# A change to a kernel

A Trainium2 kernel in raw Bass. Each change is traced through the code before it is run; then its result is given, and at the end why.

## The inputs

From the reference program:

~~~python
kernel_name = 'mk_flamingo_gated_d2_seqx_r8_1b9f37'
~~~

The reference program's inputs, by name, type and shape:

~~~text
x: float32 [16, 128, 256]
ctx_1024: float32 [16, 128, 128]
mask_BxS2_bf1: bool [16, 128]
g_xattn: float32 [2]
g_ffn: float32 [2]
L0_xattn_Wq: float32 [256, 2048]
L0_xattn_Wk: float32 [128, 2048]
L0_xattn_Wv: float32 [128, 2048]
L0_xattn_Wo: float32 [2048, 256]
L0_xattn_gq: float32 [128]
L0_xattn_gk: float32 [128]
L0_ffn_gate_W_packed: int32 [2048, 128]
L0_ffn_gate_scales: float32 [2048, 8]
L0_ffn_up_W_packed: int32 [2048, 128]
L0_ffn_up_scales: float32 [2048, 8]
L0_ffn_down_W_packed: int32 [256, 1024]
L0_ffn_down_scales: float32 [256, 64]
L1_xattn_Wq: float32 [256, 2048]
L1_xattn_Wk: float32 [128, 1024]
L1_xattn_Wv: float32 [128, 1024]
L1_xattn_Wo: float32 [2048, 256]
L1_ffn_W_router: float32 [8, 256]
L1_ffn_W_sgate: float32 [1, 256]
L1_ffn_Ws_gate_up: float32 [256, 1408]
L1_ffn_Ws_down: float32 [704, 256]
L1_ffn_We_gate_up: float32 [8, 256, 352]
L1_ffn_We_down: float32 [8, 176, 256]
~~~

## The kernel

This version passes the check below. Parts that the changes do not touch are left out, as marked.

~~~python
from contextlib import ExitStack
import concourse.bass as bass
from concourse import mybir
F32 = mybir.dt.float32
F32R = mybir.dt.float32r
I32 = mybir.dt.int32
U8 = mybir.dt.uint8
F8 = mybir.dt.float8e3
ALU = mybir.AluOpType
ACT = mybir.ActivationFunctionType
AX = mybir.AxisListType
P = 128
B = 16
D = 256
KD = D // P
H = 16
GB = 4
G = B // GB
N = GB * P
QH = 4
NQ = H // QH
EPS = 1e-5
MASKED = -float(2 ** 100)
SKV = 8
I_SH, I_MOE, E = 704, 176, 8
REST = I_SH % P
FULL = I_SH - REST
NF0 = 2048
def f32(ap):
    return ap.bitcast(F32)
class Core:
    def __init__(self, nc, ctx):
        self.nc, self.ctx = nc, ctx
        self.x = self.sb("x_sb", [P, B, D])
        self.ident = self.sb("ident", [P, P])
        self.gates = self.sb("gates", [P, 4])
        self.half = self.sb("half", [P, 16])
        self.bn, self.mv, self.rstd = self.sb("bn", [P, GB, 6]), self.sb("mv", [P, 7, GB]), self.sb("rstd", [P, GB])
        self.bank = [ctx.enter_context(nc.psum_tensor(f"bank{i}", [P, N], F32)) for i in range(8)]
        self.sems = []
        self.x_loaded = self.sem("x_loaded_first"), self.sem("x_loaded_rest")
    def sem(self, name):
        self.sems.append(self.nc.alloc_semaphore(name))
        return self.sems[-1]
    def recycle_semaphores(self, kept):
        self.nc.clear_and_free_semaphores([s for s in self.sems if s not in kept])
        self.sems = list(kept)
        self.nc.all_engine_barrier()
    def sb(self, name, shape, dt=F32):
        return self.ctx.enter_context(self.nc.sbuf_tensor(name, shape, dt))
    def two_views(self, name, shape, ctx):
        offset = (self.nc.sbuf_base + 31) // 32 * 32
        rounded = ctx.enter_context(self.nc.sbuf_tensor(f"{name}_lo", shape, F32R))
        return self.nc.alloc_sbuf_tensor_at(f"{name}_raw", shape, F32, offset=offset), rounded
def three_pass(nc, out, w, x, start, stop):
    nc.tensor.matmul(out, w[0], x[0], start=start, stop=False)
    nc.tensor.matmul(out, w[0], x[1], start=False, stop=False)
    return nc.tensor.matmul(out, w[1], x[0], start=False, stop=stop)
class TokenNorm:
    def __init__(self, nc, core, name, tiles=None):
        self.nc, self.core = nc, core
        self.bn, self.mv, self.rstd = tiles or (core.bn, core.mv, core.rstd)
        self.stats_ready, self.halves_ready, self.moments_ready, self.rstd_ready = self.sems = [
            core.sem(f"{n}_{name}") for n in ("stats_ready", "halves_ready", "moments_ready", "rstd_ready")]
    def statistics(self, dve, m):
        for b in range(GB):
            self.batch_statistics(m, b)
        self.moments(dve, m)
    def batch_statistics(self, m, b):
        self.nc.vector.bn_stats(self.bn[:, b, :], flat(self.core.x[:, bass.ds(m * GB + b, 1), :])).then_inc(self.stats_ready, 1)
# ... lines 71 to 83 left out
    def root(self, pool, m):
        pool.wait_ge(self.moments_ready, m + 1)
        self.nc.gpsimd.tensor_tensor(self.rstd[:, :], self.mv[:, 1, :], self.core.half[:, 0:GB], ALU.pow).then_inc(self.rstd_ready, 1)
    def normalise(self, dve, m, xn, ready):
        for b in range(GB):
            self.normalise_batch(dve, m, b, xn, ready)
    def normalise_batch(self, dve, m, b, xn, ready):
        if b == 0:
            dve.wait_ge(self.rstd_ready, m + 1)
        last = self.nc.vector.tensor_scalar(xn[:, b, :], flat(self.core.x[:, bass.ds(m * GB + b, 1), :]), self.mv[:, 0, b:b + 1],
                                            self.rstd[:, b:b + 1], ALU.subtract, ALU.mult)
        if b == GB - 1:
            last.then_inc(ready, 1)
def credit(name):
    return {"k_summed": 2, "pc_ready": 1, "out_read": 1}.get(name, 0)
def flat(ap):
    return ap.rearrange("p a b -> p (a b)")
class EarlyWeights:
    def __init__(self, nc, core, offset, a):
        def at(name, shape, first):
            return nc.alloc_sbuf_tensor_at(name, shape, F32, offset=offset + 4 * first)
        self.v, self.k, self.o = at("v_early", [P, SKV * P], 0), at("k_early", [P, SKV * P], SKV * P), at("o_early", [P, H, D], 2 * SKV * P)
        self.ctx = at("ctx_early", [P, B, P], 2 * SKV * P + H * D)
        self.loaded = {n: core.sem(f"{n}_early_loaded") for n in "vkoc"}
        self.a = a
    def load(self, sp):
        a = self.a
        sp.dma_start(self.v[:, :], a["L1_xattn_Wv"]).then_inc(self.loaded["v"], 16)
        sp.dma_start(self.k[:, :], a["L1_xattn_Wk"]).then_inc(self.loaded["k"], 16)
        sp.dma_start(self.ctx[:, :, :], a["ctx_1024"].rearrange("b s c -> s b c")).then_inc(self.loaded["c"], 16)
        sp.dma_start(self.o[:, :, :], a["L1_xattn_Wo"].rearrange("(h d) e -> d h e", d=P)).then_inc(self.loaded["o"], 16)
def prepare_attention(nc, core, layer, Wq, Wk, Wv, Wo, w, a, early, norm):
# ... lines 116 to 120 left out
    with ExitStack() as ctx:
        def sb(name, shape, dt=F32):
            return ctx.enter_context(nc.sbuf_tensor(f"{name}_p{layer}", shape, dt))
        def sem(name):
            return core.sem(f"{name}_p{layer}")
# ... lines 126 to 149 left out
        def is_product(n):
            return units[n][0] in ("vo", "m")
        def before(n):
            return sum(is_product(k) == is_product(n) for k in range(n))
# ... lines 154 to 177 left out
                def _(pool):
                    nc.gpsimd.memset(core.ident[:, :], 0.0).then_inc(zeroed, 1)
                    nc.gpsimd.memset(core.half[:, :], -0.5).then_inc(made, 1)
                    pool.wait_ge(zeroed, 1)
                    nc.gpsimd.affine_select(out=core.ident[:, :], in_=core.ident[:, :], compare_op=ALU.not_equal,
                                            fill=1.0, base=0, pattern=[[-1, P]], channel_multiplier=1).then_inc(ident_made, 1)
                    pool.wait_ge(made, 1)
                    pool.wait_ge(raw_hi, 2)
                    nc.gpsimd.tensor_tensor(w["q"][1][:, 1, :], q_raw[:, 1, :], f32(w["q"][0][:, 1, :]), ALU.subtract)
            else:
                @block.gpsimd
                def _(pool):
                    norm.root(pool, 0)
# ... lines 191 to 229 left out
            def target(kind, i, part):
                if kind == "vo":
                    return flat(w["vo"][part][:, 2 * i:2 * i + 2, :])
                return w["q"][part].rearrange("p k (h c) -> p h k c", c=P)[:, 2 * i:2 * i + 2, :, :]
            def bank_view(n, kind):
                return core.bank[n % 8][:, :].rearrange("p (h k c) -> p h k c", h=2, k=KD) if kind == "m" else core.bank[n % 8][:, :]
# ... lines 236 to 290 left out
    order = []
# ... lines 292 to 309 left out
    order = []
    def heads(names, i, k):
        group, j = divmod(k + i // GB - 1, NQ)
        if k + i // GB < G * NQ:
            order.extend((group, name, i % GB, j + 1) for name in names.split())
    def project(i, k):
        group, j = divmod(k - 1, NQ)
        if k < G * NQ:
            order.extend((group, name, i, j) for name in ("Q", "Qc"))
    def beside(words, g, routed):
        for word in words.split():
            name, i = word[:-1], int(word[-1])
            if name in ROUTE:
                if routed >= 0:
                    order.append((routed + 1, name, i, NQ - 1))
            elif name in NEXT:
                if g + 1 < G:
                    order.append((g, name, i, NQ - 1))
            elif g:
                order.append((g - 1, name, i, NQ))
# ... lines 330 to 366 left out
ROUTE = ("SR", "NA", "NM", "NB", "NX", "RT", "RL", "RS", "RQ", "RK", "PL", "SC")
NEXT = ("LNA", "LNB", "LA", "LM", "LB", "X", "CT", "CM", "CN")
PROJ = ("K", "Kc", "Kq", "Kr", "KN", "KH", "KT", "KTc", "Q", "Qc", "Qv", "Qq", "Qr", "Qp", "QT", "QTc")
RING = ("X", "CT", "K", "Q", "KT", "QT", "SR", "NX", "RT", "RK", "XF")
DRAINED = {"Kc": "K", "Qc": "Q", "Qv": "Q", "KTc": "KT", "QTc": "QT", "RL": "RT", "PL": "RK"}
def orders_of():
    def each(j, *names):
        return [(name, i, j) for i in range(4) for name in names]
# ... lines 375 to 391 left out
def attention(nc, core, layer, w, a, gate_up, norm, norm_after, packed, router):
    L = layer
    ctx_dram = a["ctx_1024"]
    with ExitStack() as ctx:
        def sb(name, shape, dt=F32):
            return ctx.enter_context(nc.sbuf_tensor(f"{name}_a{L}", shape, dt))
        def pair(name, shape):
            return [sb(f"{name}_{p}", shape, F32R) for p in ("hi", "lo")]
        sems = {}
        def sem(name):
            if name not in sems:
                sems[name] = core.sem(f"{name}_a{L}")
            return sems[name]
# ... lines 405 to 433 left out
        def out_of(b):
            return out_bank[b // 2][:, b % 2 * D:(b % 2 + 1) * D]
        def quads(g, j):
            return g * NQ + j
        def nth(per, m, i):
            return m * per + (i + 1)
        def round_of(name, g, j):
            if name in PROJ:
                return quads(g, j + 1)
            if name in NEXT:
                return g + 1
            if name in ROUTE:
                return max(g - 1, 0)
            if name == "E":
                return g
            return quads(g, j)
# ... lines 450 to 466 left out
        def walk(emit):
            if L == 0:
                for s in orders["start"]:
                    emit("start", -1, *s)
                with emit.engine.Fori(0, G - 1) as g:
                    for s in orders["body"]:
                        emit("body", g, *s)
                for s in orders["last"]:
                    emit("last", G - 1, *s)
            else:
                for g, *s in flat_order:
                    emit("flat", g, *s)
        def bank_of(part, g, name, i, j):
            fill = (DRAINED.get(name, name), i, j)
            if L == 0:
                return proj_bank[rings[part][1][fill]] if fill in rings[part][1] else None
            return proj_bank[flat_ring.index((g, *fill)) % 2] if (g, *fill) in flat_ring else None
# ... lines 484 to 486 left out
                def load(g):
                    src = ctx_dram[bass.ds(g * GB, GB)].rearrange("b s c -> s b c")
                    sp.dma_start(ctx_raw[:, :, :], src).then_inc(sem("ctx_loaded"), 16)
# ... lines 490 to 799 left out
def flamingo(nc, a, out):
    with ExitStack() as whole:
# ... lines 802 to 804 left out
        for layer in range(2):
# ... lines 806 to 809 left out
            else:
                whole.enter_context(nc.sbuf_tensor("router_space", [P, ROUTER_SPACE // 4], F32))
                router = Router(nc, core, a, shared_space)
            home = (nc.sbuf_base + 31) // 32 * 32
            with ExitStack() as ctx:
                def pair(name, shape):
                    return [ctx.enter_context(nc.sbuf_tensor(f"{name}_{p}{layer}", shape, F32R)) for p in ("hi", "lo")]
                def sb(name, shape, dt=F32):
                    return ctx.enter_context(nc.sbuf_tensor(f"{name}{layer}", shape, dt))
# ... lines 819 to 841 left out
class PackedWeights:
    BLOCK = 32
    CODE_BITS = 0xB8 - 256 << 24
    W = 3 * P
    def __init__(self, nc, core, a, offset):
        self.nc, self.a = nc, a
        def at(name, shape, dt=F32):
            tile = nc.alloc_sbuf_tensor_at(f"{name}_dq", shape, dt, offset=self.end)
            self.end += 4 * int(shape[1] if len(shape) == 2 else shape[1] * shape[2] * shape[3])
            return tile
        self.end = offset
        self.words = at("words", [P, NF0 // P, 3, P], I32)
        self.scale_raw = at("scale_raw", [P, 3 * P])
        self.scale = at("scale", [P, NF0 // P, 3, 8])
        self.loaded = core.sem("packed_loaded")
    def load(self, sp):
        a = self.a
        def rows(v):
            return v.rearrange("(t p) c -> p t c", p=P)
        for m, name in enumerate(("gate", "up")):
            sp.dma_start(self.words[:, :, m, :], rows(a[f"L0_ffn_{name}_W_packed"])).then_inc(self.loaded, 16)
            sp.dma_start(self.scale_raw[:, m * P:(m + 1) * P].rearrange("p (t c) -> p t c", c=8), rows(a[f"L0_ffn_{name}_scales"])).then_inc(self.loaded, 16)
        for e in range(KD):
            sp.dma_start(self.words[:, :, 2, e * (P // 2):(e + 1) * (P // 2)],
                         a["L0_ffn_down_W_packed"][e * P:(e + 1) * P].rearrange("p (t c) -> p t c", c=P // 2)).then_inc(self.loaded, 16)
        sp.dma_start(self.scale_raw[:, 2 * P:3 * P].rearrange("p (e c) -> p e c", e=KD),
                     a["L0_ffn_down_scales"].rearrange("(e p) c -> p e c", p=P)).then_inc(self.loaded, 16)
    LOADS = 7
# ... lines 870 to 873 left out
        def at(name, shape, *kinds):
            tiles = [nc.alloc_sbuf_tensor_at(f"{name}_{view}", shape, dt, offset=self.end) for view, dt in kinds]
            self.end += 4 * shape[1] * shape[2]
            return tiles
# ... lines 878 to 885 left out
    def load(self, dma, a):
        shared = a["L1_ffn_Ws_gate_up"].rearrange("(k c) n -> c k n", c=P)
        for half in range(2):
            dma.dma_start(self.ws_raw[:, :, half * FULL:(half + 1) * FULL], shared[:, :, half * I_SH:half * I_SH + FULL]).then_inc(self.loaded, 16)
            dma.dma_start(self.ws_raw[:, :, 2 * FULL + half * REST:2 * FULL + (half + 1) * REST],
                          shared[:, :, half * I_SH + FULL:(half + 1) * I_SH]).then_inc(self.loaded, 16)
        for k in range(KD):
            dma.dma_start(self.we_raw[:, k, :].rearrange("p (e n) -> p e n", e=E),
                          a["L1_ffn_We_gate_up"][:, k * P:(k + 1) * P, :].rearrange("e c n -> c e n")).then_inc(self.loaded, 16)
    def columns(self, i):
        return [slice(2 * FULL, 2 * I_SH)] if i == SLOTS - 1 else [slice(half * FULL + i * P, half * FULL + (i + 1) * P) for half in range(2)]
    def xt_of(self, part, k, m):
        return self.xt[part][:, m, k * N:(k + 1) * N]
    def transpose_tokens(self, m, k, bank):
        for b in range(GB):
            last = self.nc.tensor.transpose(bank[:, b * P:(b + 1) * P], self.router.pay[:, m * GB + b, k * P:(k + 1) * P], self.core.ident[:, :])
        last.then_inc(self.filled, 1)
    def tokens_hi(self, act, m, k, bank):
        act.wait_ge(self.filled, 2 * m + k + 1)
        self.nc.scalar.activation(self.xt_of(0, k, m), bank[:, :], ACT.Copy).then_inc(self.x_hi_ready, 1)
    def tokens_lo(self, dve, m, k, bank):
        dve.wait_ge(self.x_hi_ready, 2 * m + k + 1)
        self.nc.vector.tensor_tensor(self.xt_of(1, k, m), bank[:, :], f32(self.xt_of(0, k, m)), ALU.subtract).then_inc(self.released, 1)
    def weights_hi(self, act, i):
        if i == 0:
            act.wait_ge(self.loaded, 16 * 6)
        for cols in self.columns(i):
            self.nc.scalar.activation(self.ws[0][:, :, cols], self.ws_raw[:, :, cols], ACT.Copy).then_inc(self.ws_hi, 1)
    def weights_lo(self, dve, i):
        for half, cols in enumerate(self.columns(i)):
            dve.wait_ge(self.ws_hi, 2 * i + half + 1)
            last = self.nc.vector.tensor_tensor(self.ws[1][:, :, cols], self.ws_raw[:, :, cols], f32(self.ws[0][:, :, cols]), ALU.subtract)
        last.then_inc(self.ws_split, 1)
def feed_forward(nc, core, early, norm, packed):
    NT = NF0 // P
    LAG = 2
    with ExitStack() as ctx:
        def sb(name, shape, dt=F32):
            return ctx.enter_context(nc.sbuf_tensor(f"{name}_f0", shape, dt))
        def pair(name, shape):
            return [sb(f"{name}_{p}", shape, F32R) for p in ("hi", "lo")]
        sems = {}
        def sem(name):
            if name not in sems:
                sems[name] = core.sem(f"{name}_f0")
            return sems[name]
# ... lines 932 to 936 left out
        def xt_of(part, k, m):
            return xt[part][:, bass.ds((m * KD + k) * N, N)]
# ... lines 939 to 946 left out
        def out_of(b):
            return out_bank[b // 2][:, b % 2 * D:(b % 2 + 1) * D]
        ahead = {3: ["LNA 0"], 5: ["LNB 0"], 7: ["X 0", "X 1"]}
        late = {10: ["LNA 0"], 12: ["LNB 0"], 14: ["X 0", "X 1"]}
        def steps(*words, groups=0):
            return [(word.split()[0], int(word.split()[1]), groups) for word in words]
        def dequantised(i):
            return steps(*([f"CO {i + 4}"] if i + 4 < NT else []), *([f"VA {i + 3}"] if i + 3 < NT else []),
                         *([f"DG {i + 2}", f"DD {i + 2}"] if i + 2 < NT else []))
        def group_order(finish, prepare):
            rest = ["FLUSH 0"] + [f"D {i}" for i in range(NT - LAG, NT)]
            order = []
            for i in range(NT):
                order += steps(f"GU {i}") + (steps(*rest, groups=-1) if finish and i == 0 else [])
                order += steps("E 1", groups=-1) if finish and i == 1 else []
                order += steps(f"A {i}")
                order += steps("E 0", groups=-1) if finish and i == 0 else []
                order += [] if finish else dequantised(i)
                order += steps(f"D {i - LAG}") if i >= LAG else []
                order += steps(*(ahead if finish else late).get(i, []), groups=1) if prepare else []
            return order + (steps(*rest, "E 0", "E 1") if not prepare else [])
        start = steps("SC 0", "CO 0", "VA 0", "LNB 0", "CO 1", "VA 1", "X 0", "X 1", "DG 0", "DD 0", "CO 2", "DG 1", "DD 1", "VA 2", "CO 3") + group_order(False, True)
        orders = {"start": start, "body": group_order(True, True), "last": group_order(True, False)}
        per = {"X": 2, "DG": NT, "DD": NT}
# ... lines 971 to 973 left out
        for part, order in orders.items():
# ... lines 975 to 978 left out
        def nth(n, m, i):
            return m * n + (i + 1)
        def walk(emit):
            for s in orders["start"]:
                emit("start", 0, *s)
            with emit.engine.Fori(1, G - 1) as g:
                for s in orders["body"]:
                    emit("body", g, *s)
            for s in orders["last"]:
                emit("last", G - 1, *s)
        def wait_past(engine, semaphore, count):
            if not isinstance(count, int) or count > 0:
                engine.wait_ge(semaphore, count)
        with nc.Block() as block:
            @block.sync
            def _(sp):
                sp.wait_ge(sem("value_ready"), 2 * NT)
                early.load(sp)
            @block.tensor
            def _(pe):
                def bank_free(part, g, step):
                    ring, slots = rings[part]
                    k = ring.index(step)
                    if k >= 2 or part != "start":
                        before, gb = (ring, g) if k >= 2 else (rings["body"][0], g - 1)
                        n, i, groups = before[k - 2]
                        pe.wait_ge(released[n], nth(per[n], gb + groups, i))
                    return misc[slots[step]]
# ... lines 1007 to 1052 left out
                def split_hi(m, i):
                    act.wait_ge(sem("up_read"), m * NT + i + 1)
                    nc.scalar.activation(hs[0][:, i % (LAG + 1), :], hid[:, i % 2, :], ACT.Copy).then_inc(sem("h_hi_ready"), 1)
# ... lines 1056 to 1079 left out
                def split_lo(m, i):
                    dve.wait_ge(sem("h_hi_ready"), m * NT + i + 1)
                    s = i % (LAG + 1)
                    nc.vector.tensor_tensor(hs[1][:, s, :], hid[:, i % 2, :], f32(hs[0][:, s, :]), ALU.subtract).then_inc(sem("h_ready"), 1)
# ... lines 1084 to 1155 left out
REGION = 17 * P
TILES = (2 * B * P + E * (P - 1)) // P
PAY = D + 2
SLOTS = 6
DUP = 64
TAIL = I_MOE - P
STACK = DUP + TAIL
TOGETHER = 3
NF = E + 1
ROUTER_SPACE = 33792
class Router:
    def __init__(self, nc, core, a, offset):
        self.nc, self.core, self.a, self.end = nc, core, a, offset
        def at(name, shape, dt=F32):
            size = 4
            for n in shape[1:]:
                size *= n
            tile = nc.alloc_sbuf_tensor_at(f"{name}_r", shape, dt, offset=self.end)
            self.end += (size + 31) // 32 * 32
            return tile
        def sem(name):
            return core.sem(f"{name}_r")
        self.pay_space = offset
        self.pay = at("pay", [P, B, PAY])
        self.before, self.ones = at("before", [P, P], F32R), at("ones", [P, P], F32R)
# ... lines 1181 to 1198 left out
        self.rows_in = nc.dram_tensor("rows_in", (E * REGION, PAY), F32, kind="Internal").ap()
# ... lines 1200 to 1204 left out
        self.places_ready, self.rows_sent, self.router_step = sem("places_ready"), sem("rows_sent"), sem("router_step")
        self.steps = 0
    def load(self, sp):
        sp.dma_start(self.raw[0:1, :], self.a["L1_ffn_W_sgate"]).then_inc(self.loaded, 16)
        sp.dma_start(self.raw[1:NF, :], self.a["L1_ffn_W_router"]).then_inc(self.loaded, 16)
    def tensor_step(self, pe, name, m, i, bank):
        nc = self.nc
        if name == "SR":
            pe.wait_ge(self.loaded, 32)
            for k in range(KD):
                last = nc.tensor.transpose(bank[:, k * NF:(k + 1) * NF], self.raw[0:NF, k * P:(k + 1) * P], self.core.ident[0:NF, 0:NF])
        elif name == "NX":
            if i == 0:
                pe.wait_ge(self.normed, m + 1)
            for b in range(GB):
                last = nc.tensor.transpose(bank[:, b * P:(b + 1) * P], self.pay[:, m * GB + b, i * P:(i + 1) * P], self.core.ident[:, :])
        elif name == "RT":
            if m == 0:
                pe.wait_ge(self.released["SR"], 1)
            pe.wait_ge(self.released["NX"], 2 * m + 2)
            for b in range(GB):
                for k in range(KD):
                    last = nc.tensor.matmul(bank[:, b * 16:b * 16 + NF], self.tokens[:, k, b * P:(b + 1) * P], self.weights[:, k, :],
                                            start=k == 0, stop=k == KD - 1)
        elif name == "RK":
            if m == 0:
                pe.wait_ge(self.ones_made, 3)
            pe.wait_ge(self.member_ready, m + 1)
            member = self.member
            nc.tensor.matmul(bank[:, 0:GB * E], self.before[:, :], member[:, :], start=True, stop=False)
            for b in range(1, GB):
                nc.tensor.matmul(bank[:, b * E:GB * E], self.ones[:, :], member[:, 0:(GB - b) * E], start=False, stop=b == GB - 1)
            for b in range(GB):
                last = nc.tensor.matmul(bank[:, 64:64 + E], self.ones[:, :], member[:, b * E:(b + 1) * E], start=b == 0, stop=b == GB - 1)
        else:
            return
        last.then_inc(self.filled[name], 1)
    def scalar_step(self, act, name, m, i, bank):
        nc = self.nc
        if name == "SR":
            act.wait_ge(self.filled["SR"], 1)
            nc.scalar.activation(flat(self.weights[:, :, :]), bank[:, 0:KD * NF], ACT.Copy).then_inc(self.released["SR"], 1)
        elif name == "NX":
            act.wait_ge(self.filled["NX"], 2 * m + i + 1)
            if m and i == 0:
                act.wait_ge(self.filled["RT"], m)
            nc.scalar.activation(self.tokens[:, i, :], bank[:, :], ACT.Copy).then_inc(self.released["NX"], 1)
        elif name == "RL":
            act.wait_ge(self.shifted_ready, m + 1)
            nc.scalar.activation(flat(self.expd[:, :, :]), flat(self.shifted[:, :, :]), ACT.Exp).then_inc(self.exp_ready, 1)
    def chained(self, dve, ins):
        self.steps += 1
        ins.then_inc(self.router_step, 1)
        dve.wait_ge(self.router_step, self.steps)
    def vector_step(self, dve, name, m, i, bank):
        nc = self.nc
        logit, shifted, expd, sums, rsums = self.logit, self.shifted, self.expd, self.sums, self.rsums
        above, ties, rank, facts, chosen, picked = self.above, self.ties, self.rank, self.facts, self.chosen, self.picked
        own = slice(m * GB, (m + 1) * GB)
        if name == "NA":
            self.norm.batch_statistics(m, i)
        elif name == "NM":
            self.norm.moments(dve, m)
        elif name == "NB":
            self.norm.normalise_batch(dve, m, i, self.pay[:, own, 0:D], self.normed)
        elif name == "RL":
            dve.wait_ge(self.filled["RT"], m + 1)
            nc.vector.tensor_copy(logit[:, :, :], bank[:, 0:64].rearrange("p (b r) -> p b r", r=16)[:, :, 0:NF]).then_inc(self.released["RT"], 1)
            dve.wait_ge(self.released["RT"], m + 1)
            self.chained(dve, nc.vector.tensor_reduce(self.lmax[:, :], logit[:, :, 1:NF], AX.X, ALU.max))
            nc.vector.tensor_scalar(shifted[:, :, 0:1], logit[:, :, 0:1], -1.0, None, ALU.mult)
            nc.vector.tensor_tensor(shifted[:, :, 1:NF], logit[:, :, 1:NF], self.lmax[:, :].unsqueeze(2).to_broadcast([P, GB, E]),
                                    ALU.subtract).then_inc(self.shifted_ready, 1)
        elif name == "RS":
            dve.wait_ge(self.exp_ready, m + 1)
            nc.vector.tensor_reduce(sums[:, :, 0:1], expd[:, :, 1:NF], AX.X, ALU.add)
            self.chained(dve, nc.vector.tensor_scalar(sums[:, :, 1:2], expd[:, :, 0:1], 1.0, None, ALU.add))
            self.chained(dve, nc.vector.reciprocal(rsums[:, :, :], sums[:, :, :]))
            nc.vector.tensor_scalar(self.gate_s[:, own], rsums[:, :, 1:2].rearrange("p b r -> p (b r)"), self.core.gates[:, 3:4], None, ALU.mult)
            self.chained(dve, nc.vector.tensor_tensor(facts[:, 1, :, :], expd[:, :, 1:NF], rsums[:, :, 0:1].to_broadcast([P, GB, E]), ALU.mult))
        elif name == "RQ":
            prob = facts[:, 1, :, :]
            pj = prob.unsqueeze(2).to_broadcast([P, GB, E, E])
            pe_ = prob.unsqueeze(3).to_broadcast([P, GB, E, E])
            if i == 0:
                if m == 0:
                    dve.wait_ge(self.tri_made, 2)
                self.chained(dve, nc.vector.tensor_tensor(ties[:, :, :, :], pj, pe_, ALU.is_equal))
                nc.vector.tensor_tensor(above[:, :, :, :], pj, pe_, ALU.is_gt)
                self.chained(dve, nc.vector.tensor_tensor(ties[:, :, :, :], ties[:, :, :, :], self.tri[:, :, :].unsqueeze(1).to_broadcast([P, GB, E, E]), ALU.mult))
            else:
                self.chained(dve, nc.vector.tensor_tensor(above[:, :, :, :], above[:, :, :, :], ties[:, :, :, :], ALU.add))
                self.chained(dve, nc.vector.tensor_reduce(rank[:, :, :], above[:, :, :, :], AX.X, ALU.add))
                if m:
                    dve.wait_ge(self.filled["RK"], m)
                nc.vector.tensor_scalar(self.member[:, :], flat(rank[:, :, :]), 2.0, None, ALU.is_lt).then_inc(self.member_ready, 1)
                nc.vector.tensor_scalar(chosen[:, 0, :, :], rank[:, :, :], 0.0, None, ALU.is_equal)
                self.chained(dve, nc.vector.tensor_scalar(chosen[:, 1, :, :], rank[:, :, :], 1.0, None, ALU.is_equal))
        elif name == "PL" and i == 0:
            if m == 0:
                dve.wait_ge(self.counted, 6)
            dve.wait_ge(self.filled["RK"], m + 1)
            placed = bank[:, 0:GB * E].rearrange("p (b e) -> p b e", e=E)
            nc.vector.tensor_tensor(facts[:, 0, :, :], placed, self.base[:, m:m + 1, :].to_broadcast([P, GB, E]), ALU.add)
            nc.vector.tensor_tensor(self.base[:, m + 1, :], self.base[:, m, :], bank[:, 64:64 + E], ALU.add).then_inc(self.released["RK"], 1)
        elif name == "PL":
            dve.wait_ge(self.released["RK"], m + 1)
            prod = self.prod
            self.chained(dve, nc.vector.tensor_tensor(prod[:, :, :, :], chosen[:, :, :, :].rearrange("p r b e -> p r (b e)").unsqueeze(2).to_broadcast([P, 2, 3, GB * E]),
                                                      facts[:, :, :, :].rearrange("p q b e -> p q (b e)").unsqueeze(1).to_broadcast([P, 2, 3, GB * E]), ALU.mult))
            self.chained(dve, nc.vector.tensor_reduce(picked[:, :, :, :].rearrange("p r q b -> p (r q b)"),
                                                      prod[:, :, :, :].rearrange("p r q n -> p (r q n)").rearrange("p (x e) -> p x e", e=E), AX.X, ALU.add))
            nc.vector.tensor_copy(self.row_of[:, :, own], picked[:, :, 0, :])
            nc.vector.tensor_scalar(self.gate_w[:, :, own], picked[:, :, 1, :], self.core.gates[:, 3:4], None, ALU.mult)
            nc.vector.tensor_copy(self.pay[:, own, D + 1:D + 2], picked[:, 0, 2, :].unsqueeze(2)).then_inc(self.places_ready, 1)
    def scatter(self, row, where, out, done):
        self.nc.gpsimd.indirect_dma_start(out, bass.IndirectOffsetOnAxis(where, 0), row, None).then_inc(done, 16)
    def gpsimd_step(self, pool, name, m, i, bank):
        nc, before, tri, base = self.nc, self.before, self.tri, self.base
        if name == "SR":
            nc.gpsimd.memset(f32(self.ones[:, :]), 1.0).then_inc(self.ones_made, 1)
            nc.gpsimd.memset(f32(before[:, :]), 1.0).then_inc(self.ones_made, 1)
            nc.gpsimd.memset(tri[:, :, :], 1.0).then_inc(self.tri_made, 1)
            for tile, pattern, first, lanes in ((self.pay[:, :, D:D + 1], [[2 * P, B]], 0, 2), (self.facts[:, 2, :, :], [[0, GB], [1, E]], 0, 0),
                                                (base[:, 0, :], [[REGION, E]], 0, 0), (self.lane[:, :], [[0, 1]], 0, 1),
                                                (self.spill[:, :], [[P, 40]], 2 * B * P, 1), (self.number[:, :], [[1, 40]], 0, 0)):
                nc.gpsimd.iota(tile, pattern, base=first, channel_multiplier=lanes, allow_small_or_imprecise_dtypes=True).then_inc(self.counted, 1)
            pool.wait_ge(self.ones_made, 2)
            nc.gpsimd.affine_select(out=before[:, :], in_=f32(before[:, :]), compare_op=ALU.is_gt, fill=0.0, base=0,
                                    pattern=[[1, P]], channel_multiplier=-1).then_inc(self.ones_made, 1)
            pool.wait_ge(self.tri_made, 1)
            nc.gpsimd.affine_select(out=tri[:, :, :], in_=tri[:, :, :], compare_op=ALU.is_gt, fill=0.0, base=0,
                                    pattern=[[1, E], [-1, E]], channel_multiplier=0).then_inc(self.tri_made, 1)
        elif name == "NM":
            self.norm.root(pool, m)
        elif name == "SC":
            b = m * GB + i
            pool.wait_ge(self.places_ready, m + 1)
            for r in range(2):
                self.scatter(self.pay[:, b, :], self.row_of[:, r, b:b + 1], self.rows_in[:, :], self.rows_sent)
def routed_feed_forward(nc, core, a, out_dram, gate_up, router, home):
    sems = {}
    def sem(name):
        if name not in sems:
            sems[name] = core.sem(f"{name}_f1")
        return sems[name]
    def at(name, offset, shape, dt=F32):
        return nc.alloc_sbuf_tensor_at(f"{name}_f1", shape, dt, offset=offset)
    ws, we_raw, we_lo = gate_up.ws, gate_up.we_raw, gate_up.we_lo
    xt_space, xt_of = gate_up.xt_space, gate_up.xt_of
    we_hi = at("we_hi", home, [P, KD, E * 2 * I_MOE], F32R)
    ds_space = home + 4 * KD * E * 2 * I_MOE
    ds_raw, ds_lo = at("ds_raw", ds_space, [P, SLOTS, D]), at("ds_lo", ds_space, [P, SLOTS, D], F32R)
    hid = at("hid", ds_space + 4 * SLOTS * D, [P, 2, N])
    free = [gate_up.end]
    def behind(name, shape, dt=F32):
        size = 4
        for n in shape[1:]:
            size *= n
        free[0] += size
        return at(name, free[0] - size, shape, dt)
    we = [we_hi, we_lo]
    de_space = free[0]
    de_raw, de_lo = behind("de_raw", [P, 2, E, D]), at("de_lo", de_space, [P, 2, E, D], F32R)
    de = [behind("de_hi", [P, 2, E, D], F32R), de_lo]
    hs = [behind(f"hs_{n}", [P, 3, N], F32R) for n in ("hi", "lo")]
    act_space = free[0]
    act_g = behind("act_g", [P, 2, N])
    assert free[0] <= nc.sbuf_usable_end
    ds = [at("ds_hi", router.end, [P, SLOTS, D], F32R), ds_lo]
    expert_f, first, local, expert_i, row_i = [at(n, router.scratch + 160 * k, [P, 40], t) for k, (n, t) in enumerate(
        (("expert_f", F32), ("first", F32), ("local", F32), ("expert_i", I32), ("row_i", I32)))]
    past, pad_rows = at("past", router.scratch + 800, [P, 40, E]), at("pad_rows", router.scratch + 2080, [P, PAY])
    number, spill, goal, dest, base = router.number, router.spill, router.goal, router.dest, router.base
    lo_space = xt_space + 4 * G * KD * N
    xs_raw, y_sb = at("xs_raw", xt_space, [P, 3, PAY]), at("y_sb", xt_space + 4 * KD * N, [P, 3, D])
    e_act, e_hid = at("e_act", act_space, [P, 2, I_MOE]), at("e_hid", act_space + 2 * 4 * I_MOE, [P, 2, P + STACK])
    xs = [at(f"xs_{n}", lo_space + 2048 * k, [P, 2, KD * P], F32R) for k, n in enumerate(("hi", "lo"))]
    ht = [at(f"ht_{n}", lo_space + 4096 + 2048 * k, [P, 2, 2 * P], F32R) for k, n in enumerate(("hi", "lo"))]
    de_flat = [v[:, :, :, :].rearrange("p c e d -> p c (e d)") for v in de]
    y_tok = [at(f"y_tok{k}", space, [P, 2, GB, 2 * D]) for k, space in enumerate((router.pay_space, home))]
    y_tok = [y_tok[m // 2][:, m % 2, :, :] for m in range(G)]
    rows_out = nc.dram_tensor("rows_out", (2 * B * P + TILES * P, D), F32, kind="Internal").ap()
    by_token = rows_out[0:2 * B * P].rearrange("(b s r) d -> s b (r d)", s=P, r=2)
    out_bank, misc, g_bank, u_bank = core.bank[0:2], core.bank[2:4], core.bank[4:6], core.bank[6:8]
    AHEAD = 15
    LAST = G - 1
    def width(i):
        return min(P, I_SH - i * P)
    def out_of(b):
        return out_bank[b // 2][:, b % 2 * D:(b % 2 + 1) * D]
    extras = {
        0: ["NB 3 0", "NB 3 1", "NB 3 2", "NB 3 3", "SC 2 0", "SC 2 1", "SC 2 2", "SC 2 3"],
        1: ["NX 3 0", "NX 3 1", "SD 0", "SD 1", "SD 2"],
        2: ["X 1 0", "X 1 1", "RT 3", "SD 3", "SD 4", "SD 5"],
        3: ["RL 3", "SE 0", "SE 1"],
        4: ["RS 3", "RQ 3 0"],
        5: ["RQ 3 1"],
        6: ["RK 3", "SE 2", "SE 3"],
        7: ["PL 3 0", "PL 3 1", "SC 3 0", "SC 3 1", "SC 3 2", "SC 3 3", "SE 4"],
        8: ["TB 0"],
        9: ["X 2 0", "X 2 1", "SE 5"],
        10: ["X 3 0", "X 3 1", "SE 6"],
        11: ["SE 7"],
        12: ["SX 0", "SX 1", "SX 2"],
        13: ["SX 3", "SX 4", "SX 5"],
        14: ["SX 6", "SX 7"],
        18: ["CB 0 0"], 19: ["CB 0 1", "CB 1 0"], 20: ["CB 1 1"], 21: ["CB 2 0", "CB 2 1"], 22: ["CB 3 0"], 23: ["CB 3 1"],
    }
    def steps(*words):
        return [(w.split()[0], *(int(n) for n in w.split()[1:])) for w in words]
    def finish(m):
        return steps(f"FL {m}", f"D {m} 4", f"D {m} 5")
    def slot(s):
        m, i = divmod(s, SLOTS)
        out = steps(f"GU {s}")
        if i == 0 and s:
            out += finish(m - 1)
        if m and i == 1:
            out += steps(f"E {m - 1} 1")
        out += steps(f"A {s}")
        if i == 0 and s:
            out += steps(f"E {m - 1} 0")
        if i >= 2:
            out += steps(f"D {m} {i - 2}")
        return out + steps(*extras.get(s, []))
    order = steps("NA 3 0", "NA 3 1", "NA 3 2", "NA 3 3", "NM 3")
    for s in range(AHEAD):
        order += slot(s)
    order += steps("XT 0")
    for j in range(TILES + 1):
        order += steps(f"XT {j + 1}") if j + 1 < TILES else []
        order += steps(f"GE {j}") if j < TILES else []
        order += steps(f"HT {j - 1}") if j else []
        order += steps(f"DN {j - 2}") if j >= 2 else []
    order += slot(AHEAD)[:1] + steps(f"DN {TILES - 1}") + slot(AHEAD)[1:]
    for s in range(AHEAD + 1, G * SLOTS):
        order += slot(s)
    order += finish(LAST) + steps(f"E {LAST} 0", f"E {LAST} 1")
    filled = {"X": gate_up.filled, "XT": sem("xt_filled"), **router.filled}
    released = {"X": gate_up.released, "XT": sem("xt_released"), **router.released}
    ring = [s for s in order if s[0] in filled]
    def count(step):
        name, arg = step[0], step[1:]
        if name in ("X", "NX"):
            return 2 * arg[0] + arg[1] + 1
        return arg[0] + 1
    def bank_of(step):
        return misc[ring.index(step) % 2]
    def routing_bank(step):
        fill = {"RL": ("RT", *step[1:]), "PL": ("RK", step[1])}.get(step[0], step)
        return bank_of(fill) if fill in ring else None
    def routing(step):
        return step[0], step[1], step[2] if len(step) > 2 else 0, routing_bank(step)
    with nc.Block() as block:
        @block.sync
        def _(sp):
            full, tail = divmod(I_SH, P)
            shared = a["L1_ffn_Ws_down"]
            sp.dma_start(ds_raw[:, 0:full, :], shared[0:full * P].rearrange("(t p) d -> p t d", p=P)).then_inc(sem("ds_loaded"), 16)
            for lane in (0, DUP):
                sp.dma_start(ds_raw[lane:lane + tail, full, :], shared[full * P:I_SH]).then_inc(sem("ds_loaded"), 16)
            down = a["L1_ffn_We_down"].rearrange("e p d -> p e d")
            sp.wait_ge(sem("up_filled"), 4)
            sp.dma_start(de_raw[:, 0, :, :], down[0:P]).then_inc(sem("de_loaded"), 16)
            for lane, rows in ((0, TAIL), (TAIL, DUP - TAIL), (DUP, TAIL)):
                sp.dma_start(de_raw[lane:lane + rows, 1, :, :], down[P:P + rows]).then_inc(sem("de_loaded"), 16)
            sp.wait_ge(sem("table_ready"), 1)
            sp.wait_ge(sem("up_filled"), SLOTS)
            sp.wait_ge(router.rows_sent, 16 * (2 * B + E))
            for j in range(TILES):
                if j % TOGETHER == 0:
                    _, rows = nc.values_load_multi_w_load_instructions(
                        row_i[0:1, j:min(j + TOGETHER, TILES)], [mybir.EngineType.SP], min_val=0, max_val=E * REGION - P,
                        skip_runtime_bounds_check_because="the table holds rows of the experts' regions")
                row = rows[j % TOGETHER]
                if j >= 3:
                    sp.wait_ge(filled["XT"], j - 2)
                    sp.wait_ge(sem("dest_ready"), j - 2)
                sp.dma_start(xs_raw[:, j % 3, :], router.rows_in[bass.ds(row, P), :]).then_inc(sem(f"xs_loaded{j % 3}"), 16)
            for k in range(3):
                sp.wait_ge(sem(f"y_sent{k}"), 16 * len(range(k, TILES, 3)))
            sp.wait_ge(filled["X"], 2 * G)
            for m in range(G):
                if m == 2:
                    sp.wait_ge(sem("ge_filled"), TILES)
                sp.dma_start(y_tok[m], by_token[:, m * GB:(m + 1) * GB, :]).then_inc(sem(f"y_back{m}"), 16)
            def store(first, batches):
                sp.dma_start(out_dram[first:first + batches].rearrange("b s d -> s b d"), core.x[:, first:first + batches, :]).then_inc(sem("stored"), 16)
            for m in range(LAST):
                sp.wait_ge(sem("combined"), m + 1)
                store(m * GB, GB)
            for half in range(2):
                sp.wait_ge(sem("out_freed"), 2 * G - 1 + half)
                store(LAST * GB + 2 * half, 2)
            sp.wait_ge(sem("stored"), 16 * (G + 1))
        @block.tensor
        def _(pe):
            def ring_bank(step):
                k = ring.index(step)
                if k >= 2:
                    old = ring[k - 2]
                    pe.wait_ge(released[old[0]], count(old))
                return misc[k % 2]
            experts = []
            for step in order:
                name, arg = step[0], step[1:]
                bank = ring_bank(step) if step in ring else None
                if name in ROUTE:
                    router.tensor_step(pe, *routing(step))
                elif name == "X":
                    gate_up.transpose_tokens(*arg, bank)
                elif name == "GU":
                    s, = arg
                    m, i = divmod(s, SLOTS)
                    if i == 0:
                        pe.wait_ge(released["X"], 2 * m + 2)
                    if m == 0:
                        pe.wait_ge(gate_up.ws_split, i + 1)
                    if s in (AHEAD, AHEAD + 1):
                        pe.wait_ge(sem("e_hid_ready"), TILES)
                        pe.wait_ge(sem("ht_ready"), TILES)
                        pe.wait_ge(sem("y_ready"), TILES - 1 + s - AHEAD)
                    for half, (bank, cols) in enumerate(zip((g_bank[s % 2], u_bank[s % 2]), gate_up.columns(i))):
                        if s >= 2:
                            pe.wait_ge(sem("up_freed" if half or (s - 2) % SLOTS == SLOTS - 1 else "gate_freed"), s - 1)
                        for k in range(KD):
                            last = three_pass(nc, bank[:, :], [v[:, k, cols] for v in ws], [xt_of(p, k, m) for p in range(2)],
                                              k == 0, k == KD - 1)
                    last.then_inc(sem("up_filled"), 1)
                elif name == "D":
                    m, i = arg
                    s = m * SLOTS + i
                    pe.wait_ge(sem("h_ready"), s + 1)
                    if m == 0:
                        pe.wait_ge(sem("ds_split"), i + 1)
                    if i == 0 and m:
                        pe.wait_ge(sem("out_freed"), 2 * m)
                    for b in range(GB):
                        toks = slice(b * P, (b + 1) * P)
                        if i < SLOTS - 1:
                            last = three_pass(nc, out_of(b), [v[:, s % 3, toks] for v in hs], [v[:, i, :] for v in ds], i == 0 and b % 2 == 0, False)
                        else:
                            nc.tensor.matmul(out_of(b), hs[0][:, s % 3, toks], ds[0][:, i, :], start=False, stop=False)
                            last = nc.tensor.matmul(out_of(b), hs[0][:, s % 3, toks], ds[1][:, i, :], start=False, stop=b % 2 == 1)
                            if b == 1:
                                last.then_inc(sem("half_down"), 1)
                    last.then_inc(sem("down_done"), 1)
                elif name == "XT":
                    j, = arg
                    pe.wait_ge(sem(f"xs_loaded{j % 3}"), 16 * (j // 3 + 1))
                    for k in range(KD):
                        last = nc.tensor.transpose(bank[:, k * P:(k + 1) * P], xs_raw[:, j % 3, k * P:(k + 1) * P], core.ident[:, :])
                    last.then_inc(filled["XT"], 1)
                elif name == "GE":
                    j, = arg
                    if j % TOGETHER == 0:
                        if j == 0:
                            pe.wait_ge(sem("table_ready"), 1)
                        _, values = nc.values_load_multi_w_load_instructions(
                            expert_i[0:1, j:min(j + TOGETHER, TILES)], [mybir.EngineType.PE], min_val=0, max_val=E - 1,
                            skip_runtime_bounds_check_because="the table holds counts of experts, at most E - 1")
                        experts.extend(values)
                    pe.wait_ge(released["XT"], j + 1)
                    if j == 0:
                        pe.wait_ge(sem("we_split"), E)
                    if j < 2:
                        pe.wait_ge(sem("gate_freed"), AHEAD)
                        pe.wait_ge(sem("up_freed"), AHEAD)
                    else:
                        pe.wait_ge(sem("e_hid_ready"), j - 1)
                    for k in range(KD):
                        last = three_pass(nc, g_bank[j % 2][:, 0:2 * I_MOE], [v[:, j % 2, k * P:(k + 1) * P] for v in xs],
                                          [v[:, k, bass.ds(experts[j] * (2 * I_MOE), 2 * I_MOE)] for v in we], k == 0, k == KD - 1)
                    last.then_inc(sem("ge_filled"), 1)
                elif name == "HT":
                    j, = arg
                    pe.wait_ge(sem("e_hid_ready"), j + 1)
                    if j >= 2:
                        pe.wait_ge(sem("y_ready"), j - 1)
                    for c, rows in enumerate((P, STACK)):
                        last = nc.tensor.transpose(u_bank[j % 2][0:rows, c * P:(c + 1) * P], e_hid[:, j % 2, c * P:c * P + rows], core.ident[:, :])
                    last.then_inc(sem("ht_filled"), 1)
                elif name == "DN":
                    j, = arg
                    pe.wait_ge(sem("ht_ready"), j + 1)
                    if j == 0:
                        pe.wait_ge(sem("de_split"), E)
                    out, own = u_bank[j % 2][:, D:2 * D], bass.ds(experts[j] * D, D)
                    three_pass(nc, out, [v[:, j % 2, 0:P] for v in ht], [v[:, 0, own] for v in de_flat], True, False)
                    nc.tensor.matmul(out, ht[0][0:STACK, j % 2, P:2 * P], de_flat[0][0:STACK, 1, own], start=False, stop=False)
                    last = nc.tensor.matmul(out, ht[0][0:STACK, j % 2, P:2 * P], de_flat[1][0:STACK, 1, own], start=False, stop=True)
                    last.then_inc(sem("dn_filled"), 1)
        @block.scalar
        def _(act):
            def split_hi(s):
                r = width(s % SLOTS)
                act.wait_ge(sem("up_freed"), s + 1)
                nc.scalar.activation(hs[0][0:r, s % 3, :], hid[0:r, s % 2, :], ACT.Copy).then_inc(sem("h_hi_ready"), 1)
            for step in order:
                name, arg = step[0], step[1:]
                bank = bank_of(step) if step in ring else None
                if name in ROUTE:
                    router.scalar_step(act, *routing(step))
                elif name == "X":
                    gate_up.tokens_hi(act, *arg, bank)
                elif name == "SD":
                    i, = arg
                    if i == 0:
                        act.wait_ge(sem("ds_loaded"), 48)
                    nc.scalar.activation(ds[0][:, i, :], ds_raw[:, i, :], ACT.Copy).then_inc(sem("ds_hi"), 1)
                elif name == "SE":
                    e, = arg
                    cols = slice(e * 2 * I_MOE, (e + 1) * 2 * I_MOE)
                    nc.scalar.activation(we[0][:, :, cols], we_raw[:, :, cols], ACT.Copy).then_inc(sem("we_hi"), 1)
                elif name == "SX":
                    e, = arg
                    if e == 0:
                        act.wait_ge(sem("de_loaded"), 64)
                    part = (slice(0, STACK if e % 2 else P), e % 2, slice(e // 2 * 2, e // 2 * 2 + 2), slice(None))
                    nc.scalar.activation(de[0][part], de_raw[part], ACT.Copy).then_inc(sem("de_hi"), 1)
                elif name == "A":
                    s, = arg
                    r = width(s % SLOTS)
                    act.wait_ge(sem("up_filled"), s + 1)
                    nc.scalar.activation(act_g[0:r, s % 2, :], g_bank[s % 2][0:r, :], ACT.Silu).then_inc(sem("gate_freed"), 1)
                    if s % SLOTS:
                        split_hi(s - 1)
                elif name == "FL":
                    m, = arg
                    split_hi(m * SLOTS + SLOTS - 1)
                elif name == "XT":
                    j, = arg
                    act.wait_ge(filled["XT"], j + 1)
                    if j >= 2:
                        act.wait_ge(sem("ge_filled"), j - 1)
# ... lines 1641 to 1660 left out
        def _(dve):
            def split_lo(s):
                r = width(s % SLOTS)
                dve.wait_ge(sem("h_hi_ready"), s + 1)
                lo = hs[1][:, s % 3, :] if r == P else hs[0][DUP:DUP + r, s % 3, :]
                nc.vector.tensor_tensor(lo, hid[0:r, s % 2, :], f32(hs[0][0:r, s % 3, :]), ALU.subtract).then_inc(sem("h_ready"), 1)
            def chained(ins):
                router.chained(dve, ins)
# ... lines 1669 to 1694 left out
            for step in order:
# ... lines 1696 to 1719 left out
                elif name == "SE":
# ... lines 1721 to 1723 left out
                    nc.vector.tensor_tensor(we[1][:, :, cols], we_raw[:, :, cols], f32(we[0][:, :, cols]), ALU.subtract).then_inc(sem("we_split"), 1)
                elif name == "SX":
                    e, = arg
                    part = (slice(0, STACK if e % 2 else P), e % 2, slice(e // 2 * 2, e // 2 * 2 + 2), slice(None))
# ... lines 1728 to 1802 left out
_INS = ["x", "ctx_1024", "mask_BxS2_bf1", "g_xattn", "g_ffn",
# ... lines 1804 to 1807 left out
def kernel(**inputs):
# ... lines 1809 to 1813 left out
    for name in _INS:
# ... lines 1815 to 1818 left out
        aps[name] = nc.dram_tensor(f"in_{name}", v.shape, mybir.dt.from_np(v.dtype), kind="ExternalInput").ap()
    out = nc.dram_tensor("out", (B, P, D), F32, kind="ExternalOutput").ap()
# ... lines 1821 to 1824 left out
~~~

## The check

Each version is built for the chip and then run in the instruction-level simulator with its race detector on. The run must end, and the outputs must be finite and agree with the reference within bounds. A version can fail by a data race, a semaphore race, a deadlock, NaN or inf, wrong values, a read of memory that it has not written, or a refusal by the build. The simulator fills memory that was never written with NaN and refuses most reads of bytes that still belong to an earlier tile.

## Change 1, to the kernel above

~~~diff
--- before.py
+++ after.py
@@ -1406,9 +1406,9 @@
         9: ["X 2 0", "X 2 1", "SE 5"],
         10: ["X 3 0", "X 3 1", "SE 6"],
         11: ["SE 7"],
-        12: ["SX 0", "SX 1", "SX 2"],
-        13: ["SX 3", "SX 4", "SX 5"],
-        14: ["SX 6", "SX 7"],
+        12: ["SX 0", "SX 1"],
+        13: ["SX 2", "SX 3"],
+        14: ["SX 4"],
         18: ["CB 0 0"], 19: ["CB 0 1", "CB 1 0"], 20: ["CB 1 1"], 21: ["CB 2 0", "CB 2 1"], 22: ["CB 3 0"], 23: ["CB 3 1"],
     }
     def steps(*words):
@@ -1437,6 +1437,7 @@
         order += steps(f"GE {j}") if j < TILES else []
         order += steps(f"HT {j - 1}") if j else []
         order += steps(f"DN {j - 2}") if j >= 2 else []
+        order += steps(f"SX {j + 5}") if j < 3 else []
     order += slot(AHEAD)[:1] + steps(f"DN {TILES - 1}") + slot(AHEAD)[1:]
     for s in range(AHEAD + 1, G * SLOTS):
         order += slot(s)
~~~

### Trace

1. Hunk 1 shortens `extras[12..14]`: SX 0, 1 at slot 12, SX 2, 3 at slot 13, SX 4 at slot 14. SX 5, 6, 7 leave those slots. Hunk 2 adds `steps(f"SX {j + 5}") if j < 3` as the last item of tile-loop trips 0, 1 and 2. Touched: the order list of every engine, `de_raw`, `de[0]`, `de[1]` (which shares `de_raw`'s bytes), and `de_loaded`, `de_hi`, `de_split`. No shape or address changes.

2. Coverage of the pieces. SX 0 to 4, then 5, 6, 7: each appears once, ascending. `part` takes half `e % 2` and experts `e // 2 * 2` to +2. SX 5 is half 1, experts 4 and 5; SX 6 is half 0, experts 6 and 7; SX 7 is half 1, experts 6 and 7. All eight pieces are still made, so ordinal counts on `de_hi` and `de_split` keep their meaning.

3. Loading. ACT waits `de_loaded` 64 at `e == 0`, which is four DMAs of 16 and still precedes every other SX. The SP queue issues those after `up_filled` 4, far before slot 12. Closed.

4. Order by hand. AHEAD is 15; TILES is (4096 + 1016) // 128 = 39. After slots 0 to 14: XT 0; trip 0: XT 1, GE 0, SX 5; trip 1: XT 2, GE 1, HT 0, SX 6; trip 2: XT 3, GE 2, HT 1, DN 0, SX 7; trip 3: XT 4, GE 3, HT 2, DN 1. A middle trip 20 has XT 21, GE 20, HT 19, DN 18 and no SX. Trip 39 has HT 38, DN 37; then GU 15, DN 38. `ring` holds no SX, so the `misc` banks alternate as before.

5. Do trips 0 and 1 block? PE's GE 0 waits `table_ready` 1, `released["XT"]` 1, `we_split` 8, and `gate_freed` and `up_freed` 15. None needs an SX. PE's HT 0 waits `e_hid_ready` 1, which follows from GE 0. SX 5 and SX 6 sit behind work that needs no `de_split`. These two trips close.

6. Trip 2, on PE. DN 0 runs `pe.wait_ge(sem("ht_ready"), j + 1)` and, for `j == 0`, `pe.wait_ge(sem("de_split"), E)` with E = 8. The matmuls follow and only then `last.then_inc(sem("dn_filled"), 1)`. Eight splits need all of SX 0 to SX 7. SX 7 comes after DN 0 in `order`. PE itself has no SX work, so the question is whether ACT and DVE reach SX 7 without DN 0's result.

7. Who drains DN 0? Its product lies in `u_bank[0][:, D:2 * D]`, in PSUM. The Trainium skill's PSUM page says GpSimd and DMA cannot touch PSUM, and TensorE cannot read it. The reader is therefore ACT or DVE, and it produces `y_ready`. It must wait for `dn_filled` 1. The DN branch that drains it lies in left-out lines, so the draining line itself is not printed.

8. Which step holds the drain? PE's GU 15 waits `y_ready` at `TILES - 1 + s - AHEAD` = 38 immediately after DN 37, before DN 38; GU 16 waits 39, after DN 38. HT 2 waits `y_ready` 1 and comes right after DN 0 in the tile pipeline. These counts match a drain of tile j at step DN j, with both engines walking the same `order`. A drain lagged into a later step would escape, but no printed line indicates one.

9. Follow the drain at DN 0. Before SX 7, the draining engine waits for `dn_filled` 1. PE cannot give it while `de_split` is 7. If ACT drains, it never issues `de_hi` 8, so DVE's SX 7 split has no high part. If DVE drains, ACT may issue `de_hi` 8, but DVE stands in DN 0 before its own SX 7. Either choice leaves `de_split` at 7. The PSUM page states that the ScalarE and VectorE queues are strict FIFO, so SX 7 cannot overtake the blocked drain.

10. Did the earlier order avoid this? SX 6 and 7 sat at slot 14, ahead of XT 0 and every DN, so `de_split` reached 8 with no dependence on `dn_filled`. The cycle comes from the third added step alone.

11. Is there a race or stale read as well? SX 7's low part overwrites `de_raw`'s bytes through `de_lo`. It depends on the high copy, and every DN read is held by the count of 8. The guard that causes the cycle also keeps PE from reading half-made weights. Operands are SBUF to SBUF with unchanged shapes, so no build rule on space or dtype is touched.

12. Weighing: no earlier fault turned up in slots 12 to 14 or trips 0 and 1. With the drain at DN 0, the wait cycle PE DN 0 → SX 7 → drain of DN 0 → PE DN 0 holds on every schedule. The remaining doubt is only the unprinted position of the drain. The forecast is a hang with `de_split` at 7.

Verdict before the run: it deadlocks (chance of passing: 6 in 100).

### Result

The version deadlocked.

~~~text
DeadlockException: Deadlock detected!
simulate(): machine quiescent with 11 timeline(s) still parked — deadlock:
  Core 0: PE waits for DVE, DVE waits for ACT, ACT waits for PE.
  The program has branches, so an instruction said to be still to come may never run.
  Core 0: PE is stuck at I-16688 (FusedRegOps, just before kernel.py:56): de_split_f1 (Sem208) is 7 and must be >= 8. DVE I-15714 (TensorTensor, kernel.py:1730) would add 1, but DVE is stuck at it.
  Core 0: DVE is stuck at I-15714 (TensorTensor, kernel.py:1730): de_hi_f1 (Sem214) is 7 and must be >= 8. ACT I-14962 (Activation, kernel.py:1626) would add 1, but comes 1 instruction after I-14961, where ACT is stuck.
  Core 0: ACT is stuck at I-14961 (Activation, kernel.py:1660): dn_filled_f1 (Sem209) is 0 and must be >= 1. PE I-12509 (Matmult, kernel.py:1597) would add 1, but comes 8 instructions after I-16688, where PE is stuck; 38 more instructions would add to it.
  Core 0: PL is stuck at I-16377 (RegisterMove, just before kernel.py:1321): y_re
~~~

## Trying a fix

Steps 6 to 9 found this: PE needs `de_split_f1` 8 and sees 7, DVE needs `de_hi_f1` 8 and sees 7, ACT at line 1660 needs `dn_filled_f1` 1. The PL line is cut. SX 7 must precede DN 0; swapping the last two lines keeps the spread.

~~~diff
--- before.py
+++ after.py
@@ -1437,6 +1437,6 @@
         order += steps(f"GE {j}") if j < TILES else []
         order += steps(f"HT {j - 1}") if j else []
+        order += steps(f"SX {j + 5}") if j < 3 else []
         order += steps(f"DN {j - 2}") if j >= 2 else []
-        order += steps(f"SX {j + 5}") if j < 3 else []
     order += slot(AHEAD)[:1] + steps(f"DN {TILES - 1}") + slot(AHEAD)[1:]
     for s in range(AHEAD + 1, G * SLOTS):
~~~

Trip 2 becomes XT 3, GE 2, HT 1, SX 7, DN 0. The failed run already took PE and ACT up to DN 0, so nothing before SX 7 blocks there. ACT then gives `de_hi` 8 and DVE `de_split` 8 before either needs `dn_filled`. Pieces, counts, addresses and the `misc` ring stay the same. The remaining risk is a fault later in the tile loop that the hang hid, which looks small. Chance of passing: 93 in 100.

The patched version passed the check.

The run confirms that with SX 7 ahead of `DN 0` the wait cycle is gone and that no later fault shows; it was not run on a chip. The patch cures the fault by reordering alone: `de_split` must still reach `E`, and no wait is added. SX 5, 6 and 7 stay in trips 0, 1 and 2. Only the place of SX 7 behind `DN 0` is given up.

## Why change 1 failed

Change 1 put SX 7 behind `DN 0`. PE waits in `DN 0` for the eighth split, DVE waits for ACT's eighth high part, and ACT waits for the `dn_filled` that only `DN 0` gives. PE, ACT and DVE each issue their steps in `order`, and a blocked wait is not overtaken. The code gives the order, and the Trainium skill's PSUM page gives strict FIFO for ScalarE and VectorE. In the original kernel slot 14 held SX 6 and SX 7, ahead of the tile loop and so of every DN. A chip would hang too, since the waits and queues are the same; not run.

The trace in hindsight. Step 6 decided it by setting `de_split` 8 against SX 7 standing behind `DN 0`; step 9 closed the cycle.

Step 8 is wrong where it says HT 2 "comes right after DN 0 in the tile pipeline": `SX 7`, `XT 4` and `GE 3` stand between them. Its count of `y_ready` 1 holds. Step 1 is too wide in "the order list of every engine": the SP block does not walk `order`.

Steps 7 to 9 rested on left-out lines for the draining engine and its place. The message settles both: ACT waits for `dn_filled` directly before its copy for SX 7, so step 9's case "If ACT drains" is the one that occurred. The trace named no second fault, and the patched version showed none.

To carry over. When producer steps are spread through an order that several in-order engines share, find the first consumer that waits for the full count and check that every producer step stands before it. A later one deadlocks if it runs on the consumer's own engine, or if an engine that it needs must first wait for something that the blocked consumer has yet to give.
